# Moving the scan-output evacuation and skip addition of the SSM branch onto VectorE as one PSUM-reading add, with its semaphores rewired

A Trainium2 kernel in raw Bass, reviewed for correctness before it was run.

## The reference

~~~python
import numpy as np
import jax
import jax.numpy as jnp
def _softmax(x, axis=-1):
    return jax.nn.softmax(x, axis=axis)
def _gelu(x):
    return jax.nn.gelu(x, approximate=True)
def _silu(x):
    return jax.nn.silu(x)
def _sigmoid(x):
    return jax.nn.sigmoid(x)
def _layernorm(x, axis=-1, eps=1e-05):
    m = jnp.mean(x, axis=axis, keepdims=True)
    v = jnp.var(x, axis=axis, keepdims=True)
    return (x - m) / jnp.sqrt(v + eps)
def _scatter_add(tgt, idx, src, axis=0):
    return tgt.at[idx].add(src)
def _segment_sum(src, seg, n):
    return jax.ops.segment_sum(src, seg, n)
kernel_name = 'mk_flamingo_gated_d1_seqx_r4_33f162'
def setup_inputs(seed: int=0):
    np.random.seed(seed)
    _w = jnp.asarray
    def _rec_inputs():
        import jax
        import jax.numpy as jnp
        _rk = jax.random.key(seed)
        x = 4.136e-05 + 0.9999 * jax.random.normal(jax.random.fold_in(_rk, 1), (4, 512, 512), jnp.float32)
        _lenS = 512 - jax.random.randint(jax.random.fold_in(_rk, 7), (4,), 0, max(1, 512 // 4) + 1, jnp.int32)
        _lenS2 = 512 - jax.random.randint(jax.random.fold_in(_rk, 8), (4,), 0, max(1, 512 // 4) + 1, jnp.int32)
        _ctx_1024P = jax.random.normal(jax.random.fold_in(_rk, 11), (4, 16, 256), jnp.float32)
        _ctx_1024c = jax.random.dirichlet(jax.random.fold_in(_rk, 511), 0.3 * jnp.ones((16,), jnp.float32), (4, 512))
        _ctx_1024t = jnp.einsum('bsk,bkd->bsd', _ctx_1024c, _ctx_1024P)
        _ctx_1024t = _ctx_1024t * jax.lax.rsqrt(jnp.mean(jnp.square(_ctx_1024t)) + 1e-12) * 0.953939
        ctx_1024 = -0.000292821 + 1.00034 * (_ctx_1024t + 0.3 * jax.random.normal(jax.random.fold_in(_rk, 611), (4, 512, 256), jnp.float32))
        _g = jax.random.normal(jax.random.fold_in(_rk, 9001), (2, 1), jnp.float32)
        _g = jnp.sign(_g) * jnp.maximum(jnp.abs(_g), 1.0) + (_g == 0) * 1.0
        g_xattn = _g[0]
        g_ffn = _g[1]
        return (x, ctx_1024, g_xattn, g_ffn)
    x, ctx_1024, g_xattn, g_ffn = _rec_inputs()
    def _L0_xattn_setup():
        import jax, jax.numpy as jnp
        import numpy as np
        import math
        B, L, DM = (2, 512, 256)
        DS, DC, EXP = (16, 4, 2)
        DI = EXP * DM
        DR = math.ceil(DM / 16)
        DT_MIN, DT_MAX, DT_FLOOR = (0.001, 0.1, 0.0001)
        def _ssm_forward(hidden_states, z, in_proj_w, conv_w, conv_b, x_proj_w, dt_proj_w, dt_proj_b, A_log, D):
            b = hidden_states.shape[0]
            x = jnp.einsum('ed,bld->bel', in_proj_w, hidden_states)
            xp = jnp.pad(x, ((0, 0), (0, 0), (DC - 1, 0)))
            xc = jax.lax.conv_general_dilated(xp, conv_w[:, None, :], window_strides=(1,), padding='VALID', dimension_numbers=('NCH', 'OIH', 'NCH'), feature_group_count=DI)
            u = jax.nn.silu(xc + conv_b[None, :, None])
            x_dbl = jnp.einsum('ke,bel->bkl', x_proj_w, u)
            dt_lo = x_dbl[:, :DR]
            Bm = x_dbl[:, DR:DR + DS]
            Cm = x_dbl[:, DR + DS:]
            delta = jax.nn.softplus(jnp.einsum('er,brl->bel', dt_proj_w, dt_lo) + dt_proj_b[None, :, None])
            A = -jnp.exp(A_log)
            def step(state, xs):
                d_t, B_t, C_t, u_t = xs
                dA = jnp.exp(d_t[..., None] * A)
                state = state * dA + (d_t * u_t)[..., None] * B_t[:, None, :]
                y_t = jnp.einsum('ben,bn->be', state, C_t)
                return (state, y_t)
            xs = (jnp.moveaxis(delta, -1, 0), jnp.moveaxis(Bm, -1, 0), jnp.moveaxis(Cm, -1, 0), jnp.moveaxis(u, -1, 0))
            state0 = jnp.zeros((b, DI, DS), delta.dtype)
            _, ys = jax.lax.scan(step, state0, xs)
            y = jnp.moveaxis(ys, 0, -1)
            y = y + D[None, :, None] * u
            y = y * jax.nn.silu(z)
            return jnp.swapaxes(y, 1, 2)
        key = jax.random.key(seed)
        ks = jax.random.split(key, 8)
        hidden_states = jax.random.normal(ks[0], (B, L, DM), jnp.float32)
        z = jax.random.normal(ks[1], (B, DI, L), jnp.float32)
        in_proj_w = jax.random.normal(ks[2], (DI, DM), jnp.float32) * DM ** (-0.5)
        conv_w = jax.random.normal(ks[3], (DI, DC), jnp.float32) * DC ** (-0.5)
        conv_b = jnp.zeros((DI,), jnp.float32)
        x_proj_w = jax.random.normal(ks[4], (DR + 2 * DS, DI), jnp.float32) * DI ** (-0.5)
        dt_std = DR ** (-0.5)
        dt_proj_w = jax.random.uniform(ks[5], (DI, DR), jnp.float32, -dt_std, dt_std)
        dt = jnp.exp(jax.random.uniform(ks[6], (DI,), jnp.float32) * (math.log(DT_MAX) - math.log(DT_MIN)) + math.log(DT_MIN))
        dt = jnp.clip(dt, DT_FLOOR)
        dt_proj_b = dt + jnp.log(-jnp.expm1(-dt))
        A_log = jnp.log(jnp.broadcast_to(jnp.arange(1, DS + 1, dtype=jnp.float32), (DI, DS)))
        D = jnp.ones((DI,), jnp.float32)
        return dict(hidden_states=hidden_states, z=z, in_proj_w=in_proj_w, conv_w=conv_w, conv_b=conv_b, x_proj_w=x_proj_w, dt_proj_w=dt_proj_w, dt_proj_b=dt_proj_b, A_log=A_log, D=D)
    _L0_xattn_all = _L0_xattn_setup()
    _L0_xattn_in = {k: v for k, v in _L0_xattn_all.items() if k in ('in_proj_w', 'conv_w', 'conv_b', 'x_proj_w', 'dt_proj_w', 'dt_proj_b', 'A_log', 'D')}
    del _L0_xattn_all
    def _L0_ffn_setup():
        import jax, jax.numpy as jnp
        import numpy as np
        EPS = 1e-08
        def _rmsnorm(x, g):
            return g * (x * jax.lax.rsqrt(jnp.mean(x * x, axis=-1, keepdims=True) + EPS))
        def _act_quant(x):
            scale = 127.0 / jnp.clip(jnp.max(jnp.abs(x), axis=-1, keepdims=True), 0.0001, None)
            y = jnp.clip(jnp.round(x * scale), -128, 127) / scale
            return x + jax.lax.stop_gradient(y - x)
        def _ternary_quant(w):
            s = jnp.mean(jnp.abs(w))
            wq = jnp.round(jnp.tanh(w / (s + EPS))) * jnp.arctanh(s)
            return w + jax.lax.stop_gradient(wq - w)
        def _linear_bit(x, w, g):
            xq = _act_quant(_rmsnorm(x, g))
            wq = _ternary_quant(w)
            return jnp.einsum('bsd,od->bso', xq, wq)
        key = jax.random.key(seed)
        k = jax.random.split(key, 4)
        B, S, D, H = (4, 512, 512, 2048)
        std_up = float(np.sqrt(2.0 / (D + H)))
        std_dn = float(np.sqrt(2.0 / (H + D)))
        return {'x': jax.random.normal(k[0], (B, S, D), dtype=jnp.float32), 'w1': jax.random.normal(k[1], (H, D), dtype=jnp.float32) * std_up, 'g1': jnp.ones((D,), dtype=jnp.float32), 'w2': jax.random.normal(k[2], (H, D), dtype=jnp.float32) * std_up, 'g2': jnp.ones((D,), dtype=jnp.float32), 'w3': jax.random.normal(k[3], (D, H), dtype=jnp.float32) * std_dn, 'g3': jnp.ones((H,), dtype=jnp.float32)}
    _L0_ffn_all = _L0_ffn_setup()
    _L0_ffn_in = {k: v for k, v in _L0_ffn_all.items() if k in ('w1', 'g1', 'w2', 'g2', 'w3', 'g3')}
    del _L0_ffn_all
    return {'x': x, 'ctx_1024': ctx_1024, 'g_xattn': g_xattn, 'g_ffn': g_ffn, 'L0_xattn_in_proj_w': _L0_xattn_in['in_proj_w'], 'L0_xattn_conv_w': _L0_xattn_in['conv_w'], 'L0_xattn_conv_b': _L0_xattn_in['conv_b'], 'L0_xattn_x_proj_w': _L0_xattn_in['x_proj_w'], 'L0_xattn_dt_proj_w': _L0_xattn_in['dt_proj_w'], 'L0_xattn_dt_proj_b': _L0_xattn_in['dt_proj_b'], 'L0_xattn_A_log': _L0_xattn_in['A_log'], 'L0_xattn_D': _L0_xattn_in['D'], 'L0_ffn_w1': _L0_ffn_in['w1'], 'L0_ffn_g1': _L0_ffn_in['g1'], 'L0_ffn_w2': _L0_ffn_in['w2'], 'L0_ffn_g2': _L0_ffn_in['g2'], 'L0_ffn_w3': _L0_ffn_in['w3'], 'L0_ffn_g3': _L0_ffn_in['g3']}
def reference(x, ctx_1024, g_xattn, g_ffn, L0_xattn_in_proj_w, L0_xattn_conv_w, L0_xattn_conv_b, L0_xattn_x_proj_w, L0_xattn_dt_proj_w, L0_xattn_dt_proj_b, L0_xattn_A_log, L0_xattn_D, L0_ffn_w1, L0_ffn_g1, L0_ffn_w2, L0_ffn_g2, L0_ffn_w3, L0_ffn_g3):
    import jax
    import jax.numpy as jnp
    def _L0_xattn_ref(hidden_states, z, in_proj_w, conv_w, conv_b, x_proj_w, dt_proj_w, dt_proj_b, A_log, D):
        import jax, jax.numpy as jnp
        import numpy as np
        import math
        B, L, DM = (2, 512, 256)
        DS, DC, EXP = (16, 4, 2)
        DI = EXP * DM
        DR = math.ceil(DM / 16)
        DT_MIN, DT_MAX, DT_FLOOR = (0.001, 0.1, 0.0001)
        def _ssm_forward(hidden_states, z, in_proj_w, conv_w, conv_b, x_proj_w, dt_proj_w, dt_proj_b, A_log, D):
            b = hidden_states.shape[0]
            x = jnp.einsum('ed,bld->bel', in_proj_w, hidden_states)
            xp = jnp.pad(x, ((0, 0), (0, 0), (DC - 1, 0)))
            xc = jax.lax.conv_general_dilated(xp, conv_w[:, None, :], window_strides=(1,), padding='VALID', dimension_numbers=('NCH', 'OIH', 'NCH'), feature_group_count=DI)
            u = jax.nn.silu(xc + conv_b[None, :, None])
            x_dbl = jnp.einsum('ke,bel->bkl', x_proj_w, u)
            dt_lo = x_dbl[:, :DR]
            Bm = x_dbl[:, DR:DR + DS]
            Cm = x_dbl[:, DR + DS:]
            delta = jax.nn.softplus(jnp.einsum('er,brl->bel', dt_proj_w, dt_lo) + dt_proj_b[None, :, None])
            A = -jnp.exp(A_log)
            def step(state, xs):
                d_t, B_t, C_t, u_t = xs
                dA = jnp.exp(d_t[..., None] * A)
                state = state * dA + (d_t * u_t)[..., None] * B_t[:, None, :]
                y_t = jnp.einsum('ben,bn->be', state, C_t)
                return (state, y_t)
            xs = (jnp.moveaxis(delta, -1, 0), jnp.moveaxis(Bm, -1, 0), jnp.moveaxis(Cm, -1, 0), jnp.moveaxis(u, -1, 0))
            state0 = jnp.zeros((b, DI, DS), delta.dtype)
            _, ys = jax.lax.scan(step, state0, xs)
            y = jnp.moveaxis(ys, 0, -1)
            y = y + D[None, :, None] * u
            y = y * jax.nn.silu(z)
            return jnp.swapaxes(y, 1, 2)
        return _ssm_forward(hidden_states, z, in_proj_w, conv_w, conv_b, x_proj_w, dt_proj_w, dt_proj_b, A_log, D)
    def _L0_ffn_ref(x, w1, g1, w2, g2, w3, g3):
        import jax, jax.numpy as jnp
        import numpy as np
        EPS = 1e-08
        def _rmsnorm(x, g):
            return g * (x * jax.lax.rsqrt(jnp.mean(x * x, axis=-1, keepdims=True) + EPS))
        def _act_quant(x):
            scale = 127.0 / jnp.clip(jnp.max(jnp.abs(x), axis=-1, keepdims=True), 0.0001, None)
            y = jnp.clip(jnp.round(x * scale), -128, 127) / scale
            return x + jax.lax.stop_gradient(y - x)
        def _ternary_quant(w):
            s = jnp.mean(jnp.abs(w))
            wq = jnp.round(jnp.tanh(w / (s + EPS))) * jnp.arctanh(s)
            return w + jax.lax.stop_gradient(wq - w)
        def _linear_bit(x, w, g):
            xq = _act_quant(_rmsnorm(x, g))
            wq = _ternary_quant(w)
            return jnp.einsum('bsd,od->bso', xq, wq)
        swish = jax.nn.silu(_linear_bit(x, w1, g1))
        x_v = _linear_bit(x, w2, g2)
        h = swish * x_v
        return _linear_bit(h, w3, g3)
    x = x + jnp.tanh(g_xattn[0]) * _L0_xattn_ref(ctx_1024, _layernorm(x, axis=-1), L0_xattn_in_proj_w, L0_xattn_conv_w, L0_xattn_conv_b, L0_xattn_x_proj_w, L0_xattn_dt_proj_w, L0_xattn_dt_proj_b, L0_xattn_A_log, L0_xattn_D)
    x = x + jnp.tanh(g_ffn[0]) * _L0_ffn_ref(_layernorm(x, axis=-1), L0_ffn_w1, L0_ffn_g1, L0_ffn_w2, L0_ffn_g2, L0_ffn_w3, L0_ffn_g3)
    return x
_drawn_inputs = setup_inputs
def setup_inputs(seed=0):
    import zlib
    import numpy as np
    out = dict(_drawn_inputs(seed))
    spreads = {'L0_xattn_conv_b': (0.0, 0.1),
     'L0_xattn_D': (1.0, 0.2),
     'L0_ffn_g1': (1.0, 0.2),
     'L0_ffn_g2': (1.0, 0.2),
     'L0_ffn_g3': (1.0, 0.2)}
    factors = {'L0_xattn_dt_proj_w': 2.742}
    for name, (base, spread) in spreads.items():
        noise = np.random.default_rng([zlib.crc32(name.encode()), seed]).standard_normal(out[name].shape)
        drawn = base * np.exp(spread * noise) if base else spread * noise
        out[name] = jnp.asarray(drawn.astype(out[name].dtype))
    for name, factor in factors.items():
        out[name] = (out[name] * factor).astype(out[name].dtype)
    return out
~~~

## The kernel before

This version passed the check below.

Parts that the change does not touch are left out, as marked.

~~~python
from contextlib import ExitStack
import numpy as np
import concourse.bass as bass
from concourse import mybir
F32 = mybir.dt.float32
BF16 = mybir.dt.bfloat16
F8 = mybir.dt.float8e4
ALU = mybir.AluOpType
ACT = mybir.ActivationFunctionType
AX = mybir.AxisListType
P = 128
B, L, D = 4, 512, 512
DM, NS, DR, DC = 256, 16, 16, 4
H = 2048
ET = D // P
Q = 4
NH = NS // 4
KQ = B * ET
LAG_A, LAG_B, LAG_C, LAG_D, LAG_E = 4, 5, 6, 7, 8
FIRST = KQ - LAG_C
NB = 5
XB = 3
WCH = 12
MAGIC = float(1.5 * 2**23)
TERN_AT = 9
ARTANH_HALF = 0.5493061443340549
LN_EPS, RMS_EPS = 1e-5, 1e-8
def ring_order():
    jobs = [("winT", 0), ("winT", 1), ("xprojT", 0), ("dtwT", 0), ("ctxT", 0, 0), ("ctxT", 0, 1)]
    jobs += [("inproj", 0, e) for e in range(ET)] + [("xproj", 0), ("dt", 0), ("ctxT", 1, 0), ("ctxT", 1, 1)]
    for k in range(KQ):
# ... lines 32 to 34 left out
        for q in range(Q):
# ... lines 36 to 43 left out
            if q == 2:
                if k + 1 < KQ:
                    jobs.append(("dt", k + 1))
                if k >= 1:
                    jobs.append(("yzT", k - 1))
                if ftb >= 0:
                    jobs += [("aT", ftb, 0), ("aT", ftb, 1)]
# ... lines 51 to 63 left out
    for ft in range(FIRST, KQ + 1):
# ... lines 65 to 67 left out
        if ft == FIRST:
            jobs.append(("yzT", KQ - 1))
        if ft + 1 < KQ:
            jobs += [("aT", ft + 1, 0), ("aT", ft + 1, 1)]
# ... lines 72 to 74 left out
ORDER = ring_order()
RING = {job: n for n, job in enumerate(ORDER)}
# ... lines 77 to 81 left out
def flamingo_block(nc, x, ctx_in, g_xattn, g_ffn, in_proj_w, conv_w, conv_b, x_proj_w, dt_proj_w, dt_proj_b,
                   A_log, D_skip, w1, g1, w2, g2, w3, g3, out):
    scratch = nc.dram_tensor("bc_scratch", [B, 2 * NS, L], F32).ap()
    with ExitStack() as ctx:
        def sb(name, shape, dt=F32):
            return ctx.enter_context(nc.sbuf_tensor(name, shape, dt))
        def psum(name, shape, dt=F32):
            return ctx.enter_context(nc.psum_tensor(name, shape, dt))
        def sem(name):
            return ctx.enter_context(nc.semaphore(name))
# ... lines 92 to 124 left out
        du = sb("du", [P, 2, L])
        skip = sb("skip", [P, 2, L])
        b_rep = sb("b_rep", [P, 2, NH, L])
        c_rep = sb("c_rep", [P, NH, L])
        dA = sb("dA", [P, 2, NH, L])
        hb = sb("hb", [P, 4, NH, L])
        yz = sb("yz", [P, L])
        work = sb("work", [P, L])
        squares = work[:, :].bitcast(BF16)
# ... lines 134 to 153 left out
        du_ps = psum("du_ps", [P, L])
        y_ps = psum("y_ps", [P, L])
        ld_ctx = sem("ld_ctx")
        ld_win = sem("ld_win")
# ... lines 158 to 173 left out
        gate_done = sem("gate_done")
        win_done = sem("win_done")
        ctxT_done = sem("ctxT_done")
        tap_done = sem("tap_done")
        conv_done = sem("conv_done")
        u_done = sem("u_done")
        xdbl_done = sem("xdbl_done")
        sp_relu = sem("sp_relu")
        sp_w = sem("sp_w")
        sp_log = sem("sp_log")
        sp_corr = sem("sp_corr")
        sp_log1p = sem("sp_log1p")
        delta_done = sem("delta_done")
        act_seq = sem("act_seq")
        du_done = sem("du_done")
        skip_done = sem("skip_done")
        dl_bc = sem("dl_bc")
        du_bc = sem("du_bc")
        exp_done = sem("exp_done")
        dbu_done = sem("dbu_done")
        scan_done = sem("scan_done")
        hc_done = sem("hc_done")
        sum_done = sem("sum_done")
        y_out = sem("y_out")
        y_done = sem("y_done")
        yz_done = sem("yz_done")
        x1_done = sem("x1_done")
        zvar = sem("zvar")
        zrstd = sem("zrstd")
        zbias = sem("zbias")
        z_done = sem("z_done")
        fvar = sem("fvar")
        frstd = sem("frstd")
        fbias = sem("fbias")
        xn_done = sem("xn_done")
        a_mul = sem("a_mul")
        a_scale = sem("a_scale")
        a_quant = sem("a_quant")
        aT_done = sem("aT_done")
        silu_done = sem("silu_done")
        deq_done = sem("deq_done")
        h_done = sem("h_done")
        hss_done = sem("hss_done")
        h_mul = sem("h_mul")
        h_ms = sem("h_ms")
        h_rstd = sem("h_rstd")
        h_scale = sem("h_scale")
# ... lines 221 to 231 left out
        def bank(job):
            return ring[RING[job] % NB]
        def filled(eng, job):
            eng.wait_ge(full[RING[job] % NB], RING[job] // NB + 1)
        def freed_by(job):
            kind, i = job[0], job[1]
            c = job[2] if len(job) > 2 else 0
            return {
                "winT": (win_done, i + 1), "xprojT": (win_done, 3), "dtwT": (win_done, 4),
                "ctxT": (ctxT_done, 2 * i + c + 1), "inproj": (conv_done, ET * i + c + 1),
                "xproj": (xdbl_done, i + 1), "dt": (sp_relu, i + 1), "yzT": (x1_done, i + 1),
                "aT": (aT_done, 2 * i + c + 1), "gate": (silu_done, 4 * i + c + 1), "up": (h_done, 4 * i + c + 1),
                "hT": (hT_act if c % 2 else hT_dve, 2 * i + c // 2 + 1), "down": (o_done, i + 1),
# ... lines 245 to 266 left out
        def _(sp):
# ... lines 268 to 309 left out
            def load_chunk(j):
                if 2 <= j < WCH + 2:
                    sp.wait_ge(w_abs, j - 1)
                if j >= WCH + 2:
                    filled(sp, ("wT", j - WCH - 2, 3))
                sp.dma_start(chunk_buf(j), chunk_src(j % WCH)).then_inc(chunk_ld(j)[0], 16)
            def store_out(ft):
# ... lines 317 to 359 left out
        def _(pool):
            g = nc.gpsimd
            n = [0]
            def link(ins):
                n[0] += 1
                ins.then_inc(pool_seq, 1)
                pool.wait_ge(pool_seq, n[0])
            link(g.memset(ident[:, :], 0.0))
            g.affine_select(out=ident[:, :], in_=ident[:, :], compare_op=ALU.not_equal, fill=1.0, base=0,
# ... lines 369 to 376 left out
            for lo in range(4):
                link(g.affine_select(out=sel_s[:, :], in_=sel_s[:, :], compare_op=ALU.not_equal, fill=1.0,
                                     base=-32 * lo, pattern=[[-1, 32]], channel_multiplier=1))
            g.memset(ones[:, :], 1.0).then_inc(masks, 1)
            g.memset(half_neg[:, :], -0.5).then_inc(masks, 1)
            g.memset(minus_magic[:, :], -MAGIC).then_inc(masks, 1)
            def mul_du(k):
                pool.wait_ge(sp_log1p, k + 1)
                g.tensor_tensor(delta[:, k % 2, :], delta[:, k % 2, :], skip[:, k % 2, :], ALU.add)\
                 .then_inc(delta_done, 1)
                pool.wait_ge(delta_done, k + 1)
                pool.wait_ge(u_done, ET * (k // ET + 1))
                if k >= 2:
                    pool.wait_ge(du_bc, Q * (k - 1))
                g.tensor_tensor(du[:, k % 2, :], delta[:, k % 2, :], u[:, k % ET, :], ALU.mult).then_inc(du_done, 1)
            def mul_gains(ft):
                pool.wait_ge(xn_done, ft + 1)
                if ft == 0:
                    pool.wait_ge(ld_g, 16 * 3)
                g.tensor_tensor(a12[:, 0, :], a12[:, 1, :], g1b[:, :], ALU.mult).then_inc(a_mul, 1)
                pool.wait_ge(a_mul, 2 * ft + 1)
                g.tensor_tensor(a12[:, 1, :], a12[:, 1, :], g2b[:, :], ALU.mult).then_inc(a_mul, 1)
            def gated_y(k):
                pool.wait_ge(y_out, k + 1)
                pool.wait_ge(skip_done, k + 1)
                g.tensor_tensor(yz[:, :], yz[:, :], skip[:, k % 2, :], ALU.add).then_inc(y_done, 1)
                pool.wait_ge(y_done, k + 1)
                pool.wait_ge(z_done, k + 1)
                g.tensor_tensor(yz[:, :], yz[:, :], xt[:, k % 2, :], ALU.mult).then_inc(yz_done, 1)
            def h_gain(ft):
                pool.wait_ge(hss_done, 2 * (ft + 1))
                g.tensor_tensor(h[:, ft % 2, :], h[:, ft % 2, :], g3b[:, :], ALU.mult).then_inc(h_mul, 1)
            def hidden_rstd(ft):
                pool.wait_ge(h_ms, ft + 1)
                g.tensor_tensor(h_sc[:, 1:2], h_sc[:, 0:1], half_neg[:, :], ALU.pow).then_inc(h_rstd, 1)
            def row_rstd(ft):
                pool.wait_ge(fvar, ft + 1)
                g.tensor_tensor(fsc[:, 1:2], fsc[:, 0:1], half_neg[:, :], ALU.pow).then_inc(frstd, 1)
            mul_du(0)
            for k in range(KQ):
                b, et = divmod(k, ET)
                fta, ftb, ftc = k - LAG_A, k - LAG_B, k - LAG_C
                for q in range(Q):
                    s = Q * k + q
                    if q == 1 and k >= 1:
                        gated_y(k - 1)
                    if q == 2 and ftc >= 0:
                        h_gain(ftc)
                    if q == 3:
# ... lines 426 to 429 left out
                        if k + 1 < KQ:
                            mul_du(k + 1)
                    pool.wait_ge(scan_done, s + 1)
                    if s % 16 == 0:
                        pool.wait_ge(ld_c, 64 * (b + 1))
                    g.tensor_tensor(hb[:, s % 4, :, :], hb[:, s % 4, :, :], c_rep[:, :, :], ALU.mult)\
                     .then_inc(hc_done, 1)
                    if q == 0:
                        pool.wait_ge(zvar, k + 1)
                        g.tensor_tensor(zsc[:, 1:2], zsc[:, 0:1], half_neg[:, :], ALU.pow).then_inc(zrstd, 1)
                        if ftb >= 0:
# ... lines 441 to 453 left out
        def _(act):
            a = nc.scalar
            n = [0]
            EXP_LN = "natural_log_exp_and_others"
# ... lines 458 to 460 left out
            def copy_out(job, dst, src, done):
                filled(act, job)
                a.activation(dst, src, ACT.Copy).then_inc(done, 1)
            for i in range(2):
                copy_out(("winT", i), w_inT[:, i, :], bank(("winT", i))[:, :], win_done)
# ... lines 466 to 471 left out
            def tap(b, et):
                job, m = ("inproj", b, et), ET * b + et
                filled(act, job)
                if m == 0:
                    act.wait_ge(ld_small, 64)
                if b >= 1:
                    act.wait_ge(du_done, m - ET + 1)
                    act.wait_ge(skip_done, m - ET + 1)
                a.activation(u[:, et, :], bank(job)[:, :], ACT.Identity, bias=convb_col[:, et:et + 1],
                             scale=conv_col[:, et, DC - 1:DC]).then_inc(tap_done, 1)
# ... lines 482 to 484 left out
            def xproj_evac(b):
                job = ("xproj", b)
                filled(act, job)
                if b >= 1:
                    act.wait_ge(sc_out, 16 * b)
                a.activation(xdbl[:, :], bank(job)[0:DR + 2 * NS, :], ACT.Copy).then_inc(xdbl_done, 1)
            def a_link(ins):
                n[0] += 1
                ins.then_inc(act_seq, 1)
                act.wait_ge(act_seq, n[0])
            def softplus(k):
                et, kk = k % ET, k % 2
                job = ("dt", k)
                if k >= 2:
                    act.wait_ge(du_bc, Q * (k - 1))
                    act.wait_ge(du_done, k - 1)
                    act.wait_ge(y_done, k - 1)
                filled(act, job)
                bias = dtb_col[:, et:et + 1]
                a.activation(delta[:, kk, :], bank(job)[:, :], ACT.Abs, bias=bias).then_inc(act_seq, 1)
                n[0] += 1
                a.activation(skip[:, kk, :], bank(job)[:, :], ACT.Relu, bias=bias).then_inc(sp_relu, 1)
                act.wait_ge(act_seq, n[0])
                a_link(a.activation(delta[:, kk, :], delta[:, kk, :], ACT.Exp, scale=-1.0))
                a.activation(du[:, kk, :], delta[:, kk, :], ACT.Copy, bias=1.0).then_inc(sp_w, 1)
                act.wait_ge(sp_w, k + 1)
                if k >= 1:
# ... lines 512 to 516 left out
            def skip_mul(k):
                et = k % ET
                act.wait_ge(delta_done, k + 1)
                a.activation(skip[:, k % 2, :], u[:, et, :], ACT.Copy, scale=d_col[:, et:et + 1]).then_inc(skip_done, 1)
            def exps(s):
                act.wait_ge(dl_bc, s + 1)
# ... lines 523 to 531 left out
            def gate_silu(ft, c):
                job = ("gate", ft, c)
                filled(act, job)
                act.wait_ge(deq_done, ft + 1)
                a.activation(h[:, ft % 2, 512 * c:512 * c + 512], bank(job)[:, :], ACT.Silu,
                             scale=deq[:, ft % 2, 0:1]).then_inc(silu_done, 1)
            def normalise(ft):
                act.wait_ge(fbias, ft + 1)
                if ft >= 1:
                    filled(act, ("aT", ft - 1, 1))
                a.activation(a12[:, 1, :], x1[:, (ft // ET) % XB, ft % ET, :], ACT.Identity,
                             bias=fsc[:, 2:3], scale=fsc[:, 1:2]).then_inc(xn_done, 1)
            def quant(ft):
                act.wait_ge(a_scale, ft + 1)
                for i in range(2):
                    a.activation(a12[:, i, :], a12[:, i, :], ACT.Copy, bias=MAGIC,
                                 scale=aq[:, i:i + 1]).then_inc(a_quant, 1)
            ctx_evac(0)
            act.wait_ge(ld_alog, 64)
            a.activation(a_neg[:, :, :], a_neg[:, :, :], ACT.Exp).then_inc(a_done, 1)
            for et in range(ET):
                tap(0, et)
            for et in range(ET):
                silu_u(0, et)
            a.preload_act_table_set(EXP_LN)
            xproj_evac(0)
            softplus(0)
            exps(0)
            ctx_evac(1)
            def copy_y(k):
                act.wait_ge(sum_done, 2 * (k + 1))
                if k >= 1:
                    filled(act, ("yzT", k - 1))
                a.activation(yz[:, :], y_ps[:, :], ACT.Copy).then_inc(y_out, 1)
            def quant_hidden(ft):
                act.wait_ge(h_scale, ft + 1)
                a.activation(h[:, ft % 2, :], h[:, ft % 2, :], ACT.Copy, bias=MAGIC, scale=h_sc[:, 4:5])\
                 .then_inc(h_quant, 1)
            def square_sum(ft):
                act.wait_ge(h_done, 4 * (ft + 1))
                act.wait_ge(sp_log1p, min(ft + LAG_C + 1, KQ))
                for i in range(2):
                    if 2 * ft + i > 0:
                        act.wait_ge(hss_done, 2 * ft + i)
                    a.activation(squares, h[:, ft % 2, H // 2 * i:H // 2 * (i + 1)], ACT.Square,
                                 accum_out=h_ss[:, i:i + 1]).then_inc(hss_done, 1)
            def evac_hT(ft):
                for j in (1, 3):
                    job = ("hT", ft, j)
                    filled(act, job)
                    a.activation(hT[:, 4 * j:4 * j + 4, :].rearrange("p a b -> p (a b)"), bank(job)[:, :],
                                 ACT.Copy, bias=-MAGIC).then_inc(hT_act, 1)
            for k in range(KQ):
                b, et = divmod(k, ET)
                fta, ftb, ftc, ftd = k - LAG_A, k - LAG_B, k - LAG_C, k - LAG_D
                nxt = b + 1 < B
                for q in range(Q):
# ... lines 589 to 594 left out
                        if nxt:
                            silu_u(b + 1, et)
                        if ftc >= 0:
                            gate_silu(ftc, 2)
                            gate_silu(ftc, 3)
                        a.preload_act_table_set(EXP_LN)
                    if q == 3:
                        act.wait_ge(zbias, k + 1)
                        a.activation(xt[:, k % 2, :], xt[:, k % 2, :], ACT.Silu, bias=zsc[:, 2:3],
                                     scale=zsc[:, 1:2]).then_inc(z_done, 1)
                        if ftb >= 0:
                            gate_silu(ftb, 0)
                            gate_silu(ftb, 1)
                        if k + 1 < KQ:
                            a.preload_act_table_set(EXP_LN)
                    if s + 1 < Q * KQ:
                        exps(s + 1)
                    if q == 0:
                        if ftb >= 0:
                            normalise(ftb)
                        if ftd >= 0:
                            quant_hidden(ftd)
                    if q == 1:
                        if k >= 1:
                            copy_y(k - 1)
                        if ftc >= 0:
                            square_sum(ftc)
                        if ftd >= 0:
                            evac_hT(ftd)
                        if nxt and et == ET - 1:
                            xproj_evac(b + 1)
                        if ftb >= 0:
                            quant(ftb)
                    if q == 2 and k + 1 < KQ:
                        softplus(k + 1)
                    if TERN_AT < s <= TERN_AT + WCH:
                        c = s - TERN_AT - 1
                        for i in range(4):
                            filled(act, ("wT", c, i))
                            a.activation(wT_dst(c, i), wT_src(c, i), ACT.Sign, bias=minus_magic[:, :], saturate=False)\
                             .then_inc(wT_done, 1)
                    if q == 3 and et == ET - 1 and b + 2 < B:
                        ctx_evac(b + 2)
                    for c in abs_chunks(s):
                        act.wait_ge(*chunk_ld(c))
                        a.activation(chunk_buf(c), chunk_buf(c), ACT.Abs, accum_out=wsum[:, c:c + 1])\
                         .then_inc(w_abs, 1)
                    if s == TERN_AT - 1:
                        act.wait_ge(w_scale, 1)
                        a.activation(at[:, 6, :], at[:, 5, :], ACT.Ln).then_inc(at_ln, 1)
            normalise(FIRST + 1)
            quant_hidden(FIRST - 1)
            copy_y(KQ - 1)
            for ft in range(FIRST, KQ + 1):
                if ft < KQ:
                    gate_silu(ft, 2)
                    gate_silu(ft, 3)
                if ft + 1 < KQ:
                    quant(ft + 1)
                if ft < KQ:
                    square_sum(ft)
                evac_hT(ft - 1)
                if ft > FIRST and ft + 2 < KQ:
                    normalise(ft + 2)
                if ft + 1 < KQ:
                    gate_silu(ft + 1, 0)
                    gate_silu(ft + 1, 1)
                if ft == FIRST:
                    normalise(ft + 2)
                if ft < KQ:
                    quant_hidden(ft)
        @block.vector
        def _(dve):
            v = nc.vector
            n = [0]
            def mark(ins):
# ... lines 671 to 677 left out
            def conv_tap(b, et, shift):
                job, m = ("inproj", b, et), ET * b + et
                dve.wait_ge(tap_done, m + 1)
                filled(dve, job)
                return v.scalar_tensor_tensor(u[:, et, shift:L], bank(job)[:, 0:L - shift],
                                              conv_col[:, et, DC - 1 - shift:DC - shift], u[:, et, shift:L],
                                              ALU.mult, ALU.add)
            dve.wait_ge(a_done, 1)
            v.tensor_scalar(a_neg[:, :, :], a_neg[:, :, :], -1.0, None, ALU.mult).then_inc(a_done, 1)
# ... lines 687 to 690 left out
            def lost_digits(k):
                dve.wait_ge(sp_w, k + 1)
                v.scalar_tensor_tensor(delta[:, k % 2, :], du[:, k % 2, :], -1.0, delta[:, k % 2, :],
                                       ALU.add, ALU.subtract).then_inc(sp_corr, 1)
            def log1p(k):
                dve.wait_ge(sp_corr, k + 1)
# ... lines 697 to 700 left out
            def add_input(s):
# ... lines 702 to 705 left out
                if s >= 4:
                    dve.wait_ge(sum_done, (s - 4) // 2 + 1)
                v.tensor_tensor(hb[:, s % 4, :, :], du_ps[:, :].unsqueeze(1).to_broadcast([P, NH, L]),
                                b_rep[:, b % 2, :, :], ALU.mult).then_inc(dbu_done, 1)
            def scan(s):
# ... lines 711 to 713 left out
                v.tensor_tensor_scan(flat, dA[:, s % 2, :, :].rearrange("p a l -> p (a l)"), flat, 0.0,
                                     ALU.mult, ALU.add).then_inc(scan_done, 1)
            def evac_magic(job, dst, signal):
                filled(dve, job)
                v.tensor_scalar(dst, bank(job)[:, :], -MAGIC, None, ALU.add).then_inc(signal, 1)
            def mul_up(ft, c):
                job = ("up", ft, c)
                filled(dve, job)
                dve.wait_ge(silu_done, 4 * ft + c + 1)
                dst = h[:, ft % 2, 512 * c:512 * c + 512]
                v.scalar_tensor_tensor(dst, bank(job)[:, :], deq[:, ft % 2, 1:2], dst, ALU.mult, ALU.mult).then_inc(h_done, 1)
            def add_scan(k):
                bb, e2 = divmod(k, ET)
                job = ("yzT", k)
                filled(dve, job)
                if k == 0:
                    dve.wait_ge(gate_done, 1)
# ... lines 731 to 733 left out
                v.scalar_tensor_tensor(dst, bank(job)[:, :].rearrange("p (t e) -> p t e", e=P),
                                       gates[:, 0:1], dst, ALU.mult, ALU.add).then_inc(x1_done, 1)
            def row_stats(ft):
                if ft % ET == 0:
                    dve.wait_ge(x1_done, ET * (ft // ET + 1))
                return v.bn_stats(fst[:, :], x1[:, (ft // ET) % XB, ft % ET, :])
            def row_var():
                v.tensor_scalar(fsc[:, 0:1], fmv[:, 1:2], 1.0 + RMS_EPS, RMS_EPS * LN_EPS,
                                ALU.mult, ALU.add).then_inc(fvar, 1)
            def row_bias(ft):
                dve.wait_ge(frstd, ft + 1)
# ... lines 745 to 759 left out
            def weight_scales():
                dve.wait_ge(w_abs, WCH)
                v.tensor_reduce(wtot[:, :], wsum[:, :].rearrange("p (m c) -> p m c", c=4), AX.X, ALU.add)\
                 .then_inc(w_tot, 1)
                filled(dve, ("wsum", 0))
                v.tensor_scalar(wm[:, :], bank(("wsum", 0))[:, 0:3], 1.0 / (H * D), None, ALU.mult).then_inc(w_mean, 1)
                dve.wait_ge(w_mean, 1)
                link(v.tensor_scalar(at[:, 0, :], wm[:, :], RMS_EPS, None, ALU.add))
                link(v.tensor_scalar(at[:, 1, :], at[:, 0, :], 2 * ARTANH_HALF, None, ALU.mult))
                v.reciprocal(w_inv[:, :], at[:, 1, :])
                link(v.tensor_scalar(at[:, 2, :], wm[:, :], -1.0, 1.0, ALU.mult, ALU.add))
                link(v.reciprocal(at[:, 3, :], at[:, 2, :]))
                v.scalar_tensor_tensor(at[:, 5, :], wm[:, :], 1.0, at[:, 3, :], ALU.add, ALU.mult).then_inc(w_scale, 1)
                link(v.tensor_tensor(at[:, 4, :], wm[:, :], wm[:, :], ALU.mult))
                link(v.tensor_scalar(at[:, 1, :], at[:, 4, :], 1.0 / 17.0, None, ALU.mult))
                for odd in (15, 13, 11, 9, 7, 5, 3):
                    link(v.scalar_tensor_tensor(at[:, 1, :], at[:, 1, :], 1.0 / odd, at[:, 4, :], ALU.add, ALU.mult))
                link(v.scalar_tensor_tensor(alpha[:, :], at[:, 1, :], 1.0, wm[:, :], ALU.add, ALU.mult))
                link(v.tensor_scalar(at_mask[:, :], wm[:, :], 0.25, None, ALU.is_ge))
            def alpha_large():
                dve.wait_ge(at_ln, 1)
                link(v.tensor_scalar(at[:, 7, :], at[:, 6, :], 0.5, None, ALU.mult))
                link(v.copy_predicated(alpha[:, :], at_mask[:, :], at[:, 7, :]))
                dve.wait_ge(gate_done, 1)
                link(v.tensor_tensor(alpha[:, 2:3], alpha[:, 2:3], gates[:, 1:2], ALU.mult))
            def output(ft):
                b, t = divmod(ft, ET)
                job = ("down", ft)
                filled(dve, job)
                dst = x1[:, b % XB, t, :]
                v.scalar_tensor_tensor(dst, bank(job)[:, :], h_deq[:, :], dst, ALU.mult, ALU.add).then_inc(o_done, 1)
            def hidden_deq(ft):
                if ft >= 1:
                    dve.wait_ge(o_done, ft)
                link(v.tensor_scalar(h_deq[:, :], h_sc[:, 3:4], alpha[:, 2:3], 1.0 / 127.0, ALU.mult, ALU.mult))
            def square_total(ft):
                dve.wait_ge(hss_done, 2 * (ft + 1))
                return mark(v.tensor_tensor(h_ss[:, 2:3], h_ss[:, 0:1], h_ss[:, 1:2], ALU.add))
            def mean_square(ft):
                v.tensor_scalar(h_sc[:, 0:1], h_ss[:, 2:3], 1.0 / H, RMS_EPS, ALU.mult, ALU.add).then_inc(h_ms, 1)
            def hidden_scales(ft, between):
                dve.wait_ge(h_mul, ft + 1)
                link(v.tensor_reduce(h_sc[:, 2:3], h[:, ft % 2, :], AX.X, ALU.max, apply_absolute_value=True))
                dve.wait_ge(h_rstd, ft + 1)
                clip = mark(v.tensor_scalar(h_sc[:, 3:4], h_sc[:, 2:3], h_sc[:, 1:2], 1e-4, ALU.mult, ALU.max))
                between()
                after(clip)
                link(v.reciprocal(h_sc[:, 5:6], h_sc[:, 3:4]))
                v.tensor_scalar(h_sc[:, 4:5], h_sc[:, 5:6], h_sc[:, 1:2], 127.0, ALU.mult, ALU.mult)\
# ... lines 809 to 815 left out
            for k in range(KQ):
# ... lines 817 to 819 left out
                for q in range(Q):
# ... lines 821 to 827 left out
                    if q == 0:
                        dve.wait_ge(ld_xt[k % 2], 16 * (k // 2 + 1))
                        st = mark(v.bn_stats(zst[:, :], xt[:, k % 2, :]))
                        if nxt:
                            taps = mark(conv_tap(b + 1, et, 1))
                        after(st)
                        st = mark(v.bn_aggr(zmv[:, :], zst[:, :]))
                        if nxt:
                            after(taps)
                            taps = mark(conv_tap(b + 1, et, 2))
                        after(st)
                        if k >= 1:
                            dve.wait_ge(z_done, k)
                        v.tensor_scalar(zsc[:, 0:1], zmv[:, 1:2], LN_EPS, None, ALU.add).then_inc(zvar, 1)
                        if nxt:
                            after(taps)
                            conv_tap(b + 1, et, 3).then_inc(conv_done, 1)
                        if ftd >= 0:
                            hidden_deq(ftd)
                    if q == 1:
                        if ftc >= 0:
                            mul_up(ftc, 2)
                            mul_up(ftc, 3)
                        dve.wait_ge(zrstd, k + 1)
                        v.tensor_scalar(zsc[:, 2:3], zmv[:, 0:1], zsc[:, 1:2], -1.0, ALU.mult, ALU.mult)\
                         .then_inc(zbias, 1)
                        if ftb >= 0:
                            quant_scales(ftb, lambda i: evac_hT(ftd, i) if ftd >= 0 else None)
                    if q == 2:
                        if ftb >= 0:
                            evac_aT(ftb)
                        if ftc >= 0:
                            after(ss)
                            mean_square(ftc)
                        if k >= 1:
                            add_scan(k - 1)
                        if fta >= 0:
                            st = mark(row_stats(fta))
                        if k + 1 < KQ:
                            lost_digits(k + 1)
                        if fta >= 0:
                            after(st)
                            st = mark(v.bn_aggr(fmv[:, :], fst[:, :]))
                        if k + 1 < KQ:
                            log1p(k + 1)
                        if fta >= 0:
                            after(st)
                            row_var()
                    if q == 3:
                        if ftb >= 0:
                            mul_up(ftb, 0)
                            mul_up(ftb, 1)
                        if ftc >= 0:
                            hidden_scales(ftc, lambda: row_bias(fta))
                        elif fta >= 0:
                            row_bias(fta)
                    if TERN_AT <= s < TERN_AT + WCH:
                        c = s - TERN_AT
                        dve.wait_ge(*chunk_ld(WCH + c))
                        v.tensor_scalar(h[:, c % 2, :], h[:, c % 2, :], w_inv[:, c // 4:c // 4 + 1], MAGIC,
                                        ALU.mult, ALU.add).then_inc(w_tern, 1)
                    if s == TERN_AT - 1:
                        weight_scales()
                    if s == TERN_AT:
                        alpha_large()
            output(FIRST - 2)
            for ft in range(FIRST, KQ + 1):
                if ft < KQ:
                    mul_up(ft, 2)
                    mul_up(ft, 3)
                if ft == FIRST:
                    quant_scales(ft + 1, lambda i: None)
                hidden_deq(ft - 1)
                for i in range(2):
                    evac_hT(ft - 1, i)
                if ft + 1 < KQ:
                    evac_aT(ft + 1)
                if ft < KQ:
                    after(square_total(ft))
                    mean_square(ft)
                if ft == FIRST:
                    add_scan(KQ - 1)
                    link(row_stats(ft + 2))
                    link(v.bn_aggr(fmv[:, :], fst[:, :]))
                    row_var()
                if ft + 1 < KQ:
                    mul_up(ft + 1, 0)
                    mul_up(ft + 1, 1)
                if ft == FIRST:
                    row_bias(ft + 2)
# ... lines 918 to 929 left out
        def _(pe):
            mm, tr = nc.tensor.matmul, nc.tensor.transpose
            def take(job):
                n = RING[job]
                if n >= NB:
                    pe.wait_ge(*freed_by(ORDER[n - NB]))
                return bank(job), full[n % NB]
            def transpose4(job, src, rows=P, cols=P, step=P):
# ... lines 938 to 940 left out
                ins.then_inc(done, 1)
            pe.wait_ge(masks, 1)
            pe.wait_ge(ld_win, 48)
            win_nat = hb[:, 0, 0:2, :].rearrange("p a (t d) -> p (a t) d", d=DM)
            for i in range(2):
# ... lines 946 to 948 left out
            def ctx_transpose(b):
                pe.wait_ge(ld_ctx, 16 * (b + 1))
                for i in range(2):
                    transpose4(("ctxT", b, i), lambda t: ctx_nat[:, t, P * i:P * (i + 1)])
            def in_proj(b, et):
                pe.wait_ge(ctxT_done, 2 * (b + 1))
                if b == 0:
                    pe.wait_ge(win_done, 2)
                dst, done = take(("inproj", b, et))
                for i in range(2):
                    ins = mm(dst[:, :], w_inT[:, i, P * et:P * (et + 1)], ctxT[:, i, :], start=(i == 0), stop=(i == 1))
                ins.then_inc(done, 1)
            def x_proj(b, ets):
                job = ("xproj", b)
                dst, done = take(job) if 0 in ets else (bank(job), full[RING[job] % NB])
                pe.wait_ge(win_done, 3)
                for et in ets:
                    pe.wait_ge(u_done, ET * b + et + 1)
                    ins = mm(dst[0:DR + 2 * NS, :], w_xT[:, et, :], u[:, et, :], start=(et == 0), stop=(et == ET - 1))
                if ET - 1 in ets:
                    ins.then_inc(done, 1)
            def dt_proj(k):
                et = k % ET
                dst, done = take(("dt", k))
                pe.wait_ge(win_done, 4)
                pe.wait_ge(xdbl_done, k // ET + 1)
                mm(dst[:, :], w_dtT[:, P * et:P * (et + 1)], xdbl[0:DR, :], start=True, stop=True).then_inc(done, 1)
            def bcast_delta(s):
                k, q = divmod(s, Q)
                pe.wait_ge(delta_done, k + 1)
                if s == 0:
                    pe.wait_ge(masks, 2)
                if s >= 1:
                    pe.wait_ge(exp_done, s)
                mm(dl_ps[:, :], sel_q[:, q, :], delta[:, k % 2, :], start=True, stop=True).then_inc(dl_bc, 1)
            def bcast_du(s):
                k, q = divmod(s, Q)
                pe.wait_ge(du_done, k + 1)
                if s >= 1:
                    pe.wait_ge(dbu_done, s)
                mm(du_ps[:, :], sel_q[:, q, :], du[:, k % 2, :], start=True, stop=True).then_inc(du_bc, 1)
            def sum_states(p):
                k = p // 2
                pe.wait_ge(hc_done, 2 * p + 2)
                if p % 2 == 0 and k >= 1:
                    pe.wait_ge(y_out, k)
                for i in range(NH):
                    for s in (2 * p, 2 * p + 1):
                        q = s % Q
                        ins = mm(y_ps[32 * q:32 * q + 32, :], sel_s[:, :], hb[:, s % 4, i, :],
                                 start=(i == 0), stop=(i == NH - 1))
                ins.then_inc(sum_done, 1)
            def gate_up(ft, c):
                if ft == 0 and c == 0:
                    pe.wait_ge(wT_done, 4 * WCH)
                pe.wait_ge(aT_done, 2 * (ft + 1))
                for m, (name, w) in enumerate((("gate", w1T), ("up", w2T))):
                    dst, done = take((name, ft, c))
                    for t in range(ET):
                        ins = mm(dst[:, :], a12T[:, m, t, :], w[:, t, 512 * c:512 * (c + 1)],
                                 start=(t == 0), stop=(t == ET - 1))
                    ins.then_inc(done, 1)
            def transpose_w(s):
                if not TERN_AT < s <= TERN_AT + WCH:
                    return
                c = s - TERN_AT - 1
                pe.wait_ge(w_tern, c + 1)
                for i in range(4):
                    transpose4(("wT", c, i), lambda t: chunk_buf(c)[:, t, P * i:P * (i + 1)] if c < 8
# ... lines 1018 to 1025 left out
            ctx_transpose(1)
            pe.wait_ge(masks, 7)
            def transpose_hidden(ft):
                pe.wait_ge(h_quant, ft + 1)
                for j in range(4):
                    transpose4(("hT", ft, j), lambda t: h[:, ft % 2, P * (4 * j + t):P * (4 * j + t + 1)])
            def transpose_yz(k):
                pe.wait_ge(yz_done, k + 1)
                transpose4(("yzT", k), lambda t: yz[:, P * t:P * (t + 1)])
            def transpose_rows(ft):
                for i in range(2):
                    pe.wait_ge(a_quant, 2 * ft + i + 1)
                    transpose4(("aT", ft, i), lambda t: a12[:, i, P * t:P * (t + 1)])
            def down(ft):
                pe.wait_ge(hT_dve, 2 * (ft + 1))
                pe.wait_ge(hT_act, 2 * (ft + 1))
                dst, done = take(("down", ft))
                for t in range(H // P):
                    ins = mm(dst[:, :], hT[:, t, :], w3T[:, t, :], start=(t == 0), stop=(t == H // P - 1))
                ins.then_inc(done, 1)
            for k in range(KQ):
# ... lines 1047 to 1049 left out
                for q in range(Q):
# ... lines 1051 to 1095 left out
                    if s == TERN_AT - 1:
                        dst, done = take(("wsum", 0))
                        pe.wait_ge(w_tot, 1)
                        mm(dst[:, 0:3], ones[:, :], wtot[:, :], start=True, stop=True).then_inc(done, 1)
            sum_states(2 * KQ - 1)
# ... lines 1101 to 1112 left out
_INS = ['x', 'ctx_1024', 'g_xattn', 'g_ffn', 'L0_xattn_in_proj_w', 'L0_xattn_conv_w', 'L0_xattn_conv_b',
        'L0_xattn_x_proj_w', 'L0_xattn_dt_proj_w', 'L0_xattn_dt_proj_b', 'L0_xattn_A_log', 'L0_xattn_D',
        'L0_ffn_w1', 'L0_ffn_g1', 'L0_ffn_w2', 'L0_ffn_g2', 'L0_ffn_w3', 'L0_ffn_g3']
_OUTS = [((4, 512, 512), 'float32')]
def kernel(**inputs):
# ... lines 1118 to 1123 left out
    for name in _INS:
        a = _np.ascontiguousarray(inputs[name])
        arrays[f"in_{name}_dram"] = a
        args.append(nc.dram_tensor(f"in_{name}_dram", a.shape, _mybir.dt.from_np(a.dtype), kind="ExternalInput").ap())
    for i, (shape, dtype) in enumerate(_OUTS):
        dt = _mybir.dt.from_np(_np.dtype(dtype))
        args.append(nc.dram_tensor(f"out_{i}_dram", shape, dt, kind="ExternalOutput").ap())
# ... lines 1131 to 1135 left out
~~~

## The change

Each channel tile's scan output was evacuated from `y_ps` by a ScalarE copy into `yz`, and GpSimd then added the `D*u` skip term in place. The change replaces both steps with one VectorE `tensor_tensor` in `add_skip`, which reads `y_ps` and `skip` and writes `yz`. GpSimd keeps only the multiplication by the gate. `y_out` disappears, and `y_done` now says both that `y_ps` is free and that `yz` and `skip` have been dealt with, which takes work off ScalarE and GpSimd.

~~~diff
--- before.py
+++ after.py
@@ -193,9 +193,8 @@
         dbu_done = sem("dbu_done")
         scan_done = sem("scan_done")
         hc_done = sem("hc_done")
         sum_done = sem("sum_done")
-        y_out = sem("y_out")
         y_done = sem("y_done")
         yz_done = sem("yz_done")
         x1_done = sem("x1_done")
         zvar = sem("zvar")
@@ -396,11 +395,8 @@
                 g.tensor_tensor(a12[:, 0, :], a12[:, 1, :], g1b[:, :], ALU.mult).then_inc(a_mul, 1)
                 pool.wait_ge(a_mul, 2 * ft + 1)
                 g.tensor_tensor(a12[:, 1, :], a12[:, 1, :], g2b[:, :], ALU.mult).then_inc(a_mul, 1)
             def gated_y(k):
-                pool.wait_ge(y_out, k + 1)
-                pool.wait_ge(skip_done, k + 1)
-                g.tensor_tensor(yz[:, :], yz[:, :], skip[:, k % 2, :], ALU.add).then_inc(y_done, 1)
                 pool.wait_ge(y_done, k + 1)
                 pool.wait_ge(z_done, k + 1)
                 g.tensor_tensor(yz[:, :], yz[:, :], xt[:, k % 2, :], ALU.mult).then_inc(yz_done, 1)
             def h_gain(ft):
@@ -557,13 +553,8 @@
             xproj_evac(0)
             softplus(0)
             exps(0)
             ctx_evac(1)
-            def copy_y(k):
-                act.wait_ge(sum_done, 2 * (k + 1))
-                if k >= 1:
-                    filled(act, ("yzT", k - 1))
-                a.activation(yz[:, :], y_ps[:, :], ACT.Copy).then_inc(y_out, 1)
             def quant_hidden(ft):
                 act.wait_ge(h_scale, ft + 1)
                 a.activation(h[:, ft % 2, :], h[:, ft % 2, :], ACT.Copy, bias=MAGIC, scale=h_sc[:, 4:5])\
                  .then_inc(h_quant, 1)
@@ -614,10 +605,8 @@
                             normalise(ftb)
                         if ftd >= 0:
                             quant_hidden(ftd)
                     if q == 1:
-                        if k >= 1:
-                            copy_y(k - 1)
                         if ftc >= 0:
                             square_sum(ftc)
                         if ftd >= 0:
                             evac_hT(ftd)
@@ -643,9 +632,8 @@
                         act.wait_ge(w_scale, 1)
                         a.activation(at[:, 6, :], at[:, 5, :], ACT.Ln).then_inc(at_ln, 1)
             normalise(FIRST + 1)
             quant_hidden(FIRST - 1)
-            copy_y(KQ - 1)
             for ft in range(FIRST, KQ + 1):
                 if ft < KQ:
                     gate_silu(ft, 2)
                     gate_silu(ft, 3)
@@ -781,8 +769,14 @@
                 link(v.tensor_scalar(at[:, 7, :], at[:, 6, :], 0.5, None, ALU.mult))
                 link(v.copy_predicated(alpha[:, :], at_mask[:, :], at[:, 7, :]))
                 dve.wait_ge(gate_done, 1)
                 link(v.tensor_tensor(alpha[:, 2:3], alpha[:, 2:3], gates[:, 1:2], ALU.mult))
+            def add_skip(k):
+                dve.wait_ge(sum_done, 2 * (k + 1))
+                dve.wait_ge(skip_done, k + 1)
+                if k >= 1:
+                    filled(dve, ("yzT", k - 1))
+                v.tensor_tensor(yz[:, :], y_ps[:, :], skip[:, k % 2, :], ALU.add).then_inc(y_done, 1)
             def output(ft):
                 b, t = divmod(ft, ET)
                 job = ("down", ft)
                 filled(dve, job)
@@ -847,8 +841,10 @@
                     if q == 1:
                         if ftc >= 0:
                             mul_up(ftc, 2)
                             mul_up(ftc, 3)
+                        if k >= 1:
+                            add_skip(k - 1)
                         dve.wait_ge(zrstd, k + 1)
                         v.tensor_scalar(zsc[:, 2:3], zmv[:, 0:1], zsc[:, 1:2], -1.0, ALU.mult, ALU.mult)\
                          .then_inc(zbias, 1)
                         if ftb >= 0:
@@ -890,8 +886,9 @@
                         weight_scales()
                     if s == TERN_AT:
                         alpha_large()
             output(FIRST - 2)
+            add_skip(KQ - 1)
             for ft in range(FIRST, KQ + 1):
                 if ft < KQ:
                     mul_up(ft, 2)
                     mul_up(ft, 3)
@@ -990,9 +987,9 @@
             def sum_states(p):
                 k = p // 2
                 pe.wait_ge(hc_done, 2 * p + 2)
                 if p % 2 == 0 and k >= 1:
-                    pe.wait_ge(y_out, k)
+                    pe.wait_ge(y_done, k)
                 for i in range(NH):
                     for s in (2 * p, 2 * p + 1):
                         q = s % Q
                         ins = mm(y_ps[32 * q:32 * q + 32, :], sel_s[:, :], hb[:, s % 4, i, :],
~~~

## The check

The check is the build for the chip, then a run in the instruction-level simulator with its race detector on. The run must end, and the outputs must be finite and agree with the reference within bounds. The ways it can end:

A. it passes
B. a data race: two accesses to the same memory (SBUF, PSUM or DRAM) that nothing orders, a PSUM bank conflict among them
C. a semaphore race: a wait that different increments can meet, or an increment or clear that is not ordered with a wait and can change what the wait sees
D. deadlock or hang: instructions wait on each other for ever, whether the build finds the cycle, the simulator stops, or the run times out
E. NaN or inf turns up in an output or on the way
F. wrong values: finite, but they differ from the reference by more than the check allows
G. a read of memory that was never written or still holds another tile's data, or an access out of bounds
H. the build refuses the kernel: no space, an operand or instruction that the hardware rules do not allow, or a check of the builder such as low-precision accumulation
I. the chip stops the program with an error

## The review, before the run

**`y_ps`, PE writes and VectorE reads.** `add_skip(k)` waits `sum_done >= 2*(k+1)`. `sum_states` increments once per pair, so this covers pairs 2k and 2k+1 and therefore all four 32-row quadrants. The next overwrite, `sum_states(2(k+1))`, waits `y_done >= k+1`, the increment on that same read. The odd pair follows in PE order. Ring, `dl_ps`, `du_ps` and `y_ps` come to eight full-bank tensors, so no other engine shares the bank. Safe.

**`yz`.** VectorE writes, GpSimd multiplies in place, PE transposes.
- GpSimd waits `y_done >= k+1`.
- PE waits `yz_done >= k+1`.
- The next VectorE write waits `filled(dve, ("yzT", k - 1))`, which also orders it after GpSimd's earlier write. This is the wait that `copy_y` had.

**`skip`, two slots.** ScalarE's `skip_mul(k)` is covered by `skip_done >= k+1`. The slot is rewritten by `softplus(k+2)`, which waits `y_done >= k+1`, and that is now the VectorE read. The wait was already written for the last reader of `skip`, so its meaning survives.

**Counts.** `add_skip` runs for 0..14 inside the loop (`k >= 1`, argument `k-1`) and for 15 in the tail, giving 16 increments from one engine. The largest waits are 16 in `gated_y(15)` and 15 in `sum_states(30)`. GpSimd's old `y_done` increment is gone, so there is no double counting. Every shown use of `y_out` is removed.

**Deadlock inside the loop.** This is the main risk, because VectorE now blocks at q = 1.
- With k = 6, `add_skip(5)` needs `sum_done` 12, hence `hc_done` 24, hence GpSimd's product for s = 23. GpSimd does that in trip 5, before it waits on `y_done` 6 at s = 25.
- `add_input(26)` already needed `sum_done` 12, so VectorE's new wait is at most slightly earlier than an old one.
- In the other direction, GpSimd's product for s = 25 now waits for `mul_up(0,2)` and `mul_up(0,3)`. PE must therefore issue those gate/up jobs before `sum_states(12)`. ScalarE's old `copy_y` already came after `gate_silu(ftc,3)`: `square_sum` at q = 1 needs `h_done`, so that silu cannot be later. `up` follows `gate` directly in `gate_up`.
- ScalarE's `softplus(k+1)` at q = 2 waits `y_done >= k`, which VectorE issues at q = 1 without needing that softplus.
- `zrstd` for trip k is issued by GpSimd at q = 0, before it stalls in `gated_y(k-1)`.

**Tail.** VectorE runs `output(8)` and then `add_skip(15)`. The latter needs `sum_states(31)`, which PE issues first after its loop, and GpSimd's last product, which needs nothing from VectorE's tail. `output(8)` must not depend on `yzT` 15. It stood ahead of `mul_up(10,·)` before, and a five-bank ring could not have reached `yzT` 15 with those banks unread. Safe.

**Lost indirect ordering.** ScalarE no longer waits on `sum_done`, and GpSimd no longer learns ScalarE's progress through `y_out`. The visible reuses carry their own waits: `a12` and `fsc` through `xn_done`, `delta` and `du` through `du_bc` and `du_done`, `work` through `sp_log1p`, and `h_ss` through `h_done`.

**Operand rules and numerics.** The add takes one PSUM and one SBUF fp32 input, both [128, 512] from partition 0. The Trainium skill's PSUM page allows VectorE at most one PSUM tensor input, and `add_input` already has this form. The sum is the same fp32 addition without an exact copy in front.

**Least trusted place.** The hidden sync-engine order. Reloading `xt` presumably waits on `yz_done`, which now follows VectorE's q = 1 step. If such a reload stood ahead of a weight chunk that VectorE needs at the end of q = 0 (s = 12, 16 or 20), the two would lock. Chunk 15, used at s = 12, becomes loadable at about s = 11, while `yz_done` 3 comes at about s = 13. Order by availability is therefore safe.

Chances: A 87%, B 3%, C 1%, D 6%, E 0.5%, F 1%, G 0.5%, H 0.5%, I 0.5%.

Forecast: A

## The result

The version passed the check.

## Why

The change holds because the new VectorE add takes over the waits of the two instructions it replaces, and its one signal means everything that the two old signals meant.

**`y_ps`.** `add_skip(k)` waits `dve.wait_ge(sum_done, 2 * (k + 1))`. `sum_states` increments once per pair, so all four row quadrants of tile k are in. The next overwrite waits `pe.wait_ge(y_done, k)`. That order also holds by a second route: `sum_states(2k)` needs `hc_done` 4k+2, the GpSimd product for s = 4k+1. GpSimd issues that product after `gated_y(k-1)`, which itself waits `y_done >= k`.

**`skip`.** `dve.wait_ge(skip_done, k + 1)` orders the add after ScalarE's `skip_mul(k)`. The slot is next written by `softplus(k+2)`, whose existing `act.wait_ge(y_done, k - 1)` comes to `y_done >= k+1`. `y_done` still fires on the last read of `skip`, so this line needed no edit. Without the `skip_done` wait, no other shown wait of VectorE names that ScalarE write.

**`yz`.** GpSimd waits `y_done >= k+1` before its in-place product, and PE waits `yz_done`. The next VectorE write waits `filled(dve, ("yzT", k - 1))`. That wait cannot block. In trip k the call is `add_skip(k-1)`, which waits for `yzT` k-2, and `add_scan(k-2)` in trip k-1 at q = 2 has already waited for the same job on VectorE. In the tail, `add_skip(15)` needs `yzT` 14, which `add_scan(14)` waited for in trip 15.

**Place in VectorE's order.** In code order `add_skip(k-1)` stands at q = 1, and `add_scan(k-1)` stands at q = 2 of the same trip. In the tail, `add_skip(KQ - 1)` stands before the loop that holds `add_scan(KQ - 1)`. With the two swapped, `add_scan(k-1)` would wait for the transpose of `yz`. PE would wait `yz_done`, GpSimd would wait `y_done`, and the add that raises it would sit behind the waiting VectorE instruction. That is a deadlock by reading (not run).

**The new block behind `mul_up`.** GpSimd's product for s = 25 (k = 6, q = 1) now also needs `mul_up(0, 2)` and `mul_up(0, 3)`. The old path already needed their gate jobs read, because ScalarE ran `gate_silu(ftc, 3)` before `copy_y`. PE issues each `up` job directly after its `gate`.

**Counts.** The loop gives k = 0..14 and the tail gives 15, so `y_done` ends at 16, all from one engine. The largest wait is 16, in `gated_y(15)`, whose tail call is among the lines left out. Had GpSimd's old increment stayed, `y_done` would run ahead and the waits on it would pass early (not run).

**Not settled by the text.** The loads of `xt`, parts of the ScalarE and PE schedules and the sync engine's order are left out above. That they fit the new timing rests on the passing run. Whether the change saves time is not run.

## On a chip

The Trainium skill's PSUM page says that two engines meeting on one bank and quadrant raise an error and can return wrong data. Here `sum_done` and `y_done` keep PE and VectorE apart on `y_ps` by the code, but no chip run is shown, so timing and behaviour on silicon stay open.

## The review in hindsight

The forecast was right. Two steps decided it. The review saw that `y_done` keeps its meaning for `softplus` ("The wait was already written for the last reader of `skip`"). It also traced the new VectorE block at q = 1 in both directions with numbers, down to `hc_done` 24 and the `mul_up` calls that now stand ahead of GpSimd's product.

Two steps were looser than they needed to be. The tail argument, "a five-bank ring could not have reached `yzT` 15 with those banks unread", was asserted without counting ring positions, and the job order it needs is partly left out. For the `yzT` wait the review noted that it orders the write after GpSimd's earlier one and that `copy_y` had the same wait. It did not use the stronger fact that `add_scan` has already passed that wait on VectorE a trip earlier, which shows that this wait adds no blocking.

The least trusted place, the sync engine's loads, was a fair choice, since most of those lines are not visible. The run closed it without showing how.

## What to carry to other kernels

When an evacuation moves to another engine and two signals merge into one, list every waiter of the old signals and check that the new one fires on the last access each waiter guards. Then look at the new engine's own code order: the moved instruction must stand before any wait there that depends on its result. For each wait it brings, find whether that engine has already passed it; if it has, and the semaphore is not cleared in between, the wait adds no new blocking.
